# A change to a kernel

A Trainium2 kernel in Tile for eight cores. Each change is traced through the code before it is run; then its result is given, and at the end why.

## The inputs

From the reference program:

~~~python
kernel_name = 'mk_conv_attn_hybrid_d2_conv_nchw256_r4_20bed1'
~~~

The reference program's inputs, by name, type and shape, before any split over the cores:

~~~text
x: bfloat16 [8, 64, 16, 16]
L0_conv_w_reduce: bfloat16 [16, 64]
L0_conv_b_reduce: bfloat16 [16]
L0_conv_w_span: bfloat16 [144, 16]
L0_conv_b_span: bfloat16 [144]
L1_attn_att_w: bfloat16 [192]
L1_attn_z_w: bfloat16 [64, 128]
L1_attn_z_b: bfloat16 [64]
L1_attn_r_w: bfloat16 [64, 128]
L1_attn_r_b: bfloat16 [64]
L1_attn_f_w: bfloat16 [64, 128]
L1_attn_f_b: bfloat16 [64]
L1_ffn_router_w: bfloat16 [8, 64]
L1_ffn_w1: bfloat16 [8, 682, 64]
L1_ffn_w2: bfloat16 [8, 64, 682]
L1_ffn_w3: bfloat16 [8, 682, 64]
~~~

## The kernel

This version passes the check below.

~~~python
import numpy as np
import ml_dtypes
import concourse.bass as bass
from concourse import mybir
BF = mybir.dt.bfloat16
F32 = mybir.dt.float32
U32 = mybir.dt.uint32
ACT = mybir.ActivationFunctionType
OP = mybir.AluOpType
AX = mybir.AxisListType
H = 682
ORDER = ((0, 1, 2, 3, 4, 5), (0, 2, 1, 5, 3, 4), (0, 2, 1, 5, 3, 4), (2, 0, 1, 3, 4, 5))
J = 11
ALL = ("core_a", "core_b", "hbm")
def input_shard_spec():
    return {
        "x": (ALL, None, None, None),
        "L1_ffn_w1": (ALL, None, None),
        "L1_ffn_w2": (ALL, None, None),
        "L1_ffn_w3": (ALL, None, None),
    }
def _consts():
    ident = np.eye(128, dtype=np.float32)
    grp = np.zeros((128, 64))
    for g in range(16):
        grp[g, 4 * g:4 * g + 4] = 1.0
    cb = np.concatenate([ident, grp], 1).astype(ml_dtypes.bfloat16)
    avg = np.zeros((128, 128), np.float32)
    for p in range(128):
        for q in range(128):
            if (p % 64) // 2 == (q % 64) // 2:
                avg[p, q] = 1.0 / 512.0
    iot = np.tile(np.arange(8, dtype=np.float32), (128, 1))
    cf = np.concatenate([avg, iot], 1).astype(np.float32)
    return cb, cf
def kernel(tc, ins, outs):
    nc = tc.nc
    V, S, P, T, SY = nc.vector, nc.scalar, nc.gpsimd, nc.tensor, nc.sync
    out = outs[0]
    cb_np, cf_np = _consts()
    cb_d = nc.inline_tensor(cb_np, name="constb")
    cf_d = nc.inline_tensor(cf_np, name="constf")
    with tc.tile_pool(name="sb", bufs=1) as sb, \
            tc.tile_pool(name="wk", bufs=2) as wk, \
            tc.tile_pool(name="ps", bufs=1, space=bass.MemoryType.PSUM) as ps, \
            tc.manual_schedule():
        def pst(tag, shape, dt=F32, name=None):
            return ps.tile(shape, dt, name=name, tag=tag, bufs={"A": 2, "B": 2, "C": 1, "D": 1, "E": 1, "F": 1}[tag])
        def warm(tile, n):
            for _ in range(n):
                T.matmul(tile[:], wz[:, 0:128], wz[:], start=True, stop=True)
        x = ins["x"]
        xo = sb.tile([128, 128], BF, name="xo")
        xh = sb.tile([128, 32], BF, name="xh")
        cf = sb.tile([128, 136], F32, name="cf")
        cb = sb.tile([128, 192], BF, name="cb")
        wr2 = sb.tile([49, 128], BF, name="wr2")
        wspb = sb.tile([16, 9, 17], BF, name="wspb")
        bsp = sb.tile([16, 9], BF, name="bsp")
        brr = sb.tile([1, 49], BF, name="brr")
        ones = sb.tile([1, 128], BF, name="ones")
        epsr = sb.tile([1, 3], F32, name="epsr")
        onesf = sb.tile([1, 128], F32, name="onesf")
        aw = sb.tile([11, 64], BF, name="aw")
        zrf = sb.tile([64, 3, 128], BF, name="zrf")
        brow = sb.tile([128, 192], BF, name="brow")
        wn = sb.tile([62, 2, 11, 64], BF, name="wn")
        w2n = sb.tile([64, 704], BF, name="w2n")
        mineW = sb.tile([128, 6, 3, 64], BF, name="mineW")
        everyW = sb.tile([128, 3, 8, 2, 3, 64], BF, name="everyW")
        gp = sb.tile([128, 10, 18], BF, name="gp")
        mhalf = sb.tile([128, 2], F32, name="mhalf")
        pwarm = sb.tile([128, 2], F32, name="pwarm")
        wz = sb.tile([128, 256], BF, name="wz")
        WR = sb.tile([128, 49], BF, name="WR")
        WS = sb.tile([49, 9, 128], BF, name="WS")
        S.preload_act_table(ACT.Exp)
        V.memset(wz[:], 0.0)
        V.memset(wr2[:], 0.0)
        V.memset(brr[:], 1.0)
        V.memset(w2n[:, H:704], 0.0)
        V.memset(mhalf[:], -0.5)
        V.memset(epsr[:], 0.0)
        V.memset(epsr[:, 1:2], 1e-5)
        V.memset(onesf[:], 1.0)
        V.memset(ones[:], 1.0)
        V.memset(WS[:], 0.0)
        V.memset(gp[:], 0.0)
        V.memset(mineW[:, 0:5, 0:2, 62:64], 0.0)
        V.memset(mineW[:, 5, :, :], 0.0)
        xt = x[0, :, :, :].tensor
        ws_src = ins["L0_conv_w_span"][:, :]
        with nc.allow_non_contiguous_dma(reason="small weights"):
            SY.dma_start(out=xo[:], in_=x.rearrange("o c (h r) w -> o h c (r w)", h=2)[0])
            SY.dma_start(out=cf[:], in_=cf_d[:, :])
            SY.dma_start(out=wspb[:, :, 0:16], in_=bass.AP(ws_src.tensor, 0, [[144, 16], [16, 9], [1, 16]]))
            SY.dma_start(out=cb[:], in_=cb_d[:, :])
            SY.dma_start(out=wr2[0:16, 0:64], in_=ins["L0_conv_w_reduce"][:, :])
            SY.dma_start(out=wr2[32:48, 64:128], in_=ins["L0_conv_w_reduce"][:, :])
            SY.dma_start(out=xh[:], in_=bass.AP(xt, 112, [[0, 2], [256, 64], [1, 32]]))
            SY.dma_start(out=wn[:, 0], in_=ins["L1_ffn_w1"].rearrange("o (j p) c -> (o p) j c", j=J))
            SY.dma_start(out=wn[:, 1], in_=ins["L1_ffn_w3"].rearrange("o (j p) c -> (o p) j c", j=J))
            for i, nme in enumerate(("z", "r", "f")):
                SY.dma_start(out=zrf[:, i, :], in_=ins[f"L1_attn_{nme}_w"][:, :])
            for i in range(2):
                SY.dma_start(out=w2n[32 * i:32 * i + 32, 0:H],
                             in_=bass.AP(ins["L1_ffn_w2"][:, :, :].tensor, 2 * H * i, [[4 * H, 16], [H, 2], [1, H]]))
            P.dma_start(out=bsp[:], in_=ins["L0_conv_b_span"].rearrange("(g k) -> g k", k=9))
            P.dma_start(out=brr[:, 0:16], in_=ins["L0_conv_b_reduce"].rearrange("(p o) -> p o", p=1))
            P.dma_start(out=aw[0:3, :], in_=ins["L1_attn_att_w"].rearrange("(t f) -> t f", t=3))
            P.dma_start(out=aw[3:11, :], in_=ins["L1_ffn_router_w"][:, :])
        P.memset(pwarm[:], 1.0)
        P.tensor_tensor(pwarm[:], pwarm[:], mhalf[:], OP.pow)
        ident = cb[:, 0:128]
        egrp = cb[0:16, 128:192]
        avg = cf[:, 0:128]
        iota8 = cf[:, 128:136]
        P.tensor_copy(wspb[:, :, 16], bsp[:])
        P.tensor_copy(brr[:, 32:48], brr[:, 0:16])
        gst = pst("B", [128, 3], F32, name="gst")
        s12 = sb.tile([128, 3], F32, name="s12")
        sq = sb.tile([128, 128], BF, name="sq")
        V.tensor_reduce(s12[:, 0:1], xo[:], AX.X, OP.add)
        V.tensor_scalar(s12[:, 2:3], s12[:, 0:1], -1.0, None, OP.mult)
        S.activation(sq[:], xo[:], ACT.Square, accum_out=s12[:, 1:2])
        T.matmul(gst[:], onesf[:], epsr[:], start=True, stop=False)
        T.matmul(gst[:], avg, s12[:], start=False, stop=True)
        nv = sb.tile([128, 1], F32, name="nv")
        rstd = sb.tile([128, 1], F32, name="rstd")
        V.tensor_scalar(nv[:], gst[:, 0:1], gst[:, 2:3], gst[:, 1:2], OP.mult, OP.add)
        P.tensor_tensor(rstd[:], nv[:], mhalf[:, 0:1], OP.pow)
        with nc.allow_non_contiguous_dma(reason="small weights"):
            for i in range(3):
                P.dma_start(out=brow[:, 64 * i:64 * i + 64],
                            in_=bass.AP(ins[f"L1_attn_{'zrf'[i]}_b"][:].tensor, 0, [[0, 128], [1, 64]]))
        wsps = (pst("A", [49, 5, 64], F32, name="wsp0"), pst("A", [49, 4, 64], F32, name="wsp1"))
        for i, (k0, k1) in enumerate(((0, 5), (5, 9))):
            for k in range(k0, k1):
                for o in (0, 32):
                    T.matmul(wsps[i][o:o + 17, k - k0, :], wspb[:, k, :], egrp, start=True, stop=True)
            for h in range(2):
                o = slice(32 * h, 32 * h + 17)
                S.copy(WS[o, k0:k1, 64 * h:64 * h + 64], wsps[i][o, :, :])
        wrp = pst("C", [128, 49], BF, name="wrp")
        T.transpose(wrp[:], wr2[:], ident[0:49, 0:49])
        hidp = pst("B", [49, 128], F32, name="hidp")
        T.matmul(hidp[:], brr[:], ones[:], start=True, stop=False)
        V.tensor_scalar(gp[:, 1:9, 1:17], xo[:].rearrange("p (r w) -> p r w", w=16), gst[:, 0:1],
                        rstd[:, 0:1], OP.subtract, OP.mult)
        V.tensor_copy(WR[:], wrp[:])
        V.tensor_scalar(gp[0:64, 9, 1:17], xh[0:64, 16:32], gst[0:64, 0:1], rstd[0:64, 0:1],
                        OP.subtract, OP.mult)
        V.tensor_scalar(gp[64:128, 0, 1:17], xh[64:128, 0:16], gst[64:128, 0:1], rstd[64:128, 0:1],
                        OP.subtract, OP.mult)
        T.matmul(hidp[:].rearrange("p (r w) -> p r w", w=16), WR[:], gp[:, 1:9, 1:17],
                 start=False, stop=True)
        hid = sb.tile([49, 128], BF, name="hid")
        V.tensor_scalar(hid[:], hidp[:], 0.0, None, OP.max)
        prod = sb.tile([128, 9, 128], BF, name="prod")
        kms = sb.tile([128, 2, 8, 16], BF, name="kms")
        tps = pst("D", [128, 2, 64], F32, name="tps")
        tpf = tps[:].rearrange("p h c -> p (h c)")
        T.matmul(tpf, xo[:], ident, start=True, stop=False)
        def win(k0, n):
            i, j = divmod(k0, 3)
            g0 = gp[:, i:i + 8, j:j + 16]
            step = 1 if j + n <= 3 else 16
            return bass.AP(g0.tensor, g0.offset, [list(g0.ap[0]), [step, n], [18, 8], [1, 16]])
        groups = ((0, 2, "A", V), (7, 2, "F", P), (3, 2, "A", V), (2, 1, "B", V), (5, 2, "C", V))
        kmt = {}
        for k0, n, tag, eng in groups:
            km = pst(tag, [128, n, 8, 16], F32, name=f"km{k0}")
            kmt[k0] = km
            for j in range(n):
                T.matmul(km[:, j].rearrange("p r w -> p (r w)"), WS[:, k0 + j, :], hid[:],
                         start=True, stop=True)
        S.copy(kms[:], kmt[7][:])
        for k0, n, tag, eng in groups:
            eng.tensor_tensor(prod[:, k0:k0 + n, :].rearrange("p k (r w) -> p k r w", w=16),
                              kms[:] if eng is P else kmt[k0][:], win(k0, n), OP.mult)
        order = (0, 1, 3, 4, 2, 7, 8, 5, 6)
        for k in order:
            T.matmul(tpf, prod[:, k, :], ident, start=False, stop=(k == order[-1]))
        wtp = pst("F", [64, 2, 3, 64], BF, name="wtp")
        for a in range(2):
            for i in range(3):
                T.transpose(wtp[:, a, i, :], zrf[:, i, 64 * a:64 * a + 64], ident[0:64, 0:64])
        WT = sb.tile([64, 2, 192], BF, name="WT")
        awp = pst("B", [64, 11], BF, name="awp")
        T.transpose(awp[:], aw[:], ident[0:11, 0:11])
        awT = sb.tile([64, 11], F32, name="awT")
        rwT = sb.tile([64, 8], BF, name="rwT")
        S.copy(awT[:], awp[:])
        S.copy(rwT[:], awp[:, 3:11])
        w13p = pst("B", [128, 11, 64], BF, name="w13p")
        for j in range(J):
            for s in range(2):
                T.transpose(w13p[64 * s:64 * s + 64, j, 0:62], wn[:, s, j, :], ident[0:62, 0:62])
        S.copy(mineW[:, 0:5, 0:2, 0:62], w13p[:, 0:10, 0:62].rearrange("p (u a) f -> p u a f", a=2))
        S.copy(mineW[:, 5, 0, 0:62], w13p[:, 10, 0:62])
        w2p = pst("E", [128, 6, 64], BF, name="w2p")
        for j in range(J + 1):
            o = 62 * min(j, J - 1)
            T.transpose(w2p[64 * (j % 2):64 * (j % 2) + 64, j // 2, :], w2n[:, o:o + 64], ident[0:64, 0:64])
        l = sb.tile([128, 2, 64], BF, name="l")
        TH = sb.tile([128, 2, 256], F32, name="TH")
        st1 = sb.tile([128, 2, 9], F32, name="st1")
        st2 = sb.tile([128, 2, 9], F32, name="st2")
        for st in (st1, st2):
            P.memset(st[:, :, 6:9], 0.0)
            P.memset(st[:, :, 8:9], 64e-5)
        mv1 = sb.tile([128, 2, 2], F32, name="mv1")
        rs1 = sb.tile([128, 2], F32, name="rs1")
        V.bn_stats(st1[:, 0, 0:6], tps[:, 0, :])
        V.bn_stats(st1[:, 1, 0:6], tps[:, 1, :])
        V.bn_aggr(mv1[:, 0, :], st1[:, 0, :])
        V.bn_aggr(mv1[:, 1, :], st1[:, 1, :])
        V.tensor_copy(WT[:, :, 0:64], wtp[:, :, 0, :])
        V.tensor_scalar(WT[:, :, 64:192], wtp[:, :, 1:3, :].rearrange("p c a b -> p c (a b)"), 0.5, None, OP.mult)
        for h in range(2):
            P.tensor_tensor(rs1[:, h:h + 1], mv1[:, h, 1:2], mhalf[:, 0:1], OP.pow)
        for h in range(2):
            V.tensor_scalar(l[:, h, :], tps[:, h, :], mv1[:, h, 0:1], rs1[:, h:h + 1],
                            OP.subtract, OP.mult)
            if h == 0:
                V.tensor_copy(mineW[:, 0:5, 2, :], w2p[:, 0:5, :])
                P.tensor_scalar(brow[:, 64:192], brow[:, 64:192], 0.5, None, OP.mult)
        catT = sb.tile([64, 256], BF, name="catT")
        qT = sb.tile([64, 256], BF, name="qT")
        for h in range(2):
            ltA = pst("A", [64, 128], BF, name="ltA")
            ltB = pst("B", [64, 128], BF, name="ltB")
            T.transpose(ltA[:], l[:, h, :], ident)
            T.transpose(ltB[:], l[:, h, :], ident)
            V.tensor_scalar(qT[:, 128 * h:128 * h + 128], ltA[:], awT[:, 2:3], awT[:, 1:2],
                            OP.mult, OP.add)
            S.copy(catT[:, 128 * h:128 * h + 128], ltB[:])
        nmx = sb.tile([128, 2], F32, name="nmx")
        sm = sb.tile([128, 2], F32, name="sm")
        rc = sb.tile([128, 2], F32, name="rc")
        Pm = sb.tile([128, 2, 256], BF, name="Pm")
        PT = sb.tile([128, 2, 2, 128], BF, name="PT")
        U = sb.tile([128, 2, 192], BF, name="U")
        gpre = sb.tile([128, 2, 192], F32, name="gpre")
        m2 = sb.tile([128, 2, 128], F32, name="m2")
        ms = sb.tile([128, 2, 64], F32, name="ms")
        t2 = sb.tile([128, 2, 64], F32, name="t2")
        def f_ug(h):
            for a, dst in enumerate((gs, us)):
                T.matmul(dst[:, h, :], catT[:, 128 * h:128 * h + 128], WT[:, a, :], start=True, stop=True)
        gs = pst("C", [128, 2, 192], F32, name="gs")
        us = pst("F", [128, 2, 192], F32, name="us")
        g1 = sb.tile([128, 2, 192], F32, name="g1")
        def f_g1(h):
            if h == 1:
                V.tensor_copy(U[:, h], us[:, h])
            V.tensor_tensor(g1[:, h], gs[:, h], brow[:], OP.add)
            if h == 0:
                S.copy(U[:, h], us[:, h])
        f_ug(0)
        f_g1(0)
        scs = []
        for it in range(2):
            scs.append(pst("AB"[it], [128, 256], F32, name="sc"))
            T.matmul(scs[it][:], qT[:, 128 * it:128 * it + 128], catT[:], start=True, stop=True)
        f_ug(1)
        S.copy(mineW[0:64, 5, 1, :], w2p[0:64, 5, :])
        S.copy(mineW[64:128, 5, 2, :], w2p[64:128, 5, :])
        P.tensor_copy(TH[:, :, 0:64], l[:])
        with tc.collective(replica_groups=[list(range(8))], shared_outs=[everyW[:]], sems=3) as cc:
            for g, recv in enumerate(cc.sems):
                cc.remote_dma_broadcast_einops(everyW[:, g], mineW[:, 2 * g:2 * g + 2], remote_sem=recv,
                                               repeat="R p u a f -> S p R u a f")
            for g, recv in enumerate(cc.sems):
                cc.wait_inc(recv, 16, acquire=[everyW[:, g]])
        for it in range(2):
            V.tensor_reduce(nmx[:, it:it + 1], scs[it][:], AX.X, OP.max, negate=True)
        f_g1(1)
        ptps = []
        for it in range(2):
            S.activation(Pm[:, it, :], scs[it][:], ACT.Exp, bias=nmx[:, it:it + 1],
                         accum_out=sm[:, it:it + 1])
            ptp = pst("AB"[it], [128, 2, 128], BF, name="ptp")
            for jt in range(2):
                T.transpose(ptp[:, jt, :], Pm[:, it, 128 * jt:128 * jt + 128], ident)
            V.tensor_copy(PT[:, it], ptp[:])
            V.reciprocal(rc[:, it:it + 1], sm[:, it:it + 1])
        for it in range(2):
            g2 = pst("AB"[it], [128, 192], F32, name="g2")
            for jt in range(2):
                T.matmul(g2[:], PT[:, it, jt, :], U[:, jt, :], start=(jt == 0), stop=(jt == 1))
            V.scalar_tensor_tensor(gpre[:, it, :], g2[:], rc[:, it:it + 1], g1[:, it, :], OP.mult, OP.add)
            S.activation(TH[:, it, 64:256], gpre[:, it, :], ACT.Tanh)
        S.preload_act_table(ACT.Silu)
        mv2 = sb.tile([128, 2, 2], F32, name="mv2")
        rs2 = sb.tile([128, 2], F32, name="rs2")
        n = sb.tile([128, 2, 64], BF, name="n")
        wt0 = pst("E", [128, 256], F32, name="wt0")
        warm(wt0, 14)
        def f_m2(h):
            V.scalar_tensor_tensor(m2[:, h, :], TH[:, h, 128:256], 1.0, TH[:, h, 0:128], OP.add, OP.mult)
        def f_ms(h):
            V.tensor_tensor(ms[:, h, :], m2[:, h, 0:64], m2[:, h, 64:128], OP.add)
        def f_t2(h):
            V.scalar_tensor_tensor(t2[:, h, :], ms[:, h, :], 0.5, tps[:, h, :], OP.mult, OP.add)
        def f_bn(h):
            V.bn_stats(st2[:, h, 0:6], t2[:, h, :])
        def f_ag(h):
            V.bn_aggr(mv2[:, h, :], st2[:, h, :])
            P.tensor_tensor(rs2[:, h:h + 1], mv2[:, h, 1:2], mhalf[:, 0:1], OP.pow)
        for f, h in ((f_m2, 0), (f_ms, 0), (f_m2, 1), (f_t2, 0), (f_ms, 1), (f_bn, 0), (f_ag, 0),
                     (f_t2, 1), (f_bn, 1), (f_ag, 1)):
            f(h)
        for h in range(2):
            V.tensor_scalar(n[:, h, :], t2[:, h, :], mv2[:, h, 0:1], rs2[:, h:h + 1],
                            OP.subtract, OP.mult)
        nT = sb.tile([128, 256], BF, name="nT")
        for h in range(2):
            ntp = pst("CF"[h], [128, 128], BF, name="ntp")
            for o in (0, 64):
                T.transpose(ntp[o:o + 64, :], n[:, h, :], ident)
            if h == 0:
                warm(wt0, 2)
            (V.tensor_copy if h == 1 else S.copy)(nT[:, 128 * h:128 * h + 128], ntp[:])
        res = sb.tile([128, 2, 64], F32, name="res")
        t2s = sb.tile([128, 2, 2, 64], BF, name="t2s")
        for h in range(2):
            P.tensor_copy(res[:, h].rearrange("p (i a q) -> p i a q", i=2, q=2),
                          t2[:, h].rearrange("p (a i q) -> p i a q", i=2, q=2))
        def emit_residual(ep):
            for o in range(2):
                P.tensor_tensor(res[:], res[:], ye[:, ep, :, o], OP.add)
            if ep == 1:
                P.tensor_copy(t2s[:, 0], res[:])
                P.tensor_tensor(t2s[:, 1], res[:], t2s[:, 0], OP.subtract)
        ye = sb.tile([128, 4, 2, 2, 64], BF, name="ye")
        chunks = []
        for ep in range(4):
            chunks += [(ep, d) for d in ORDER[ep]]
        NCH = len(chunks)
        hhs = {}
        ys = {}
        late = []
        mults = {}
        h1t = [pst(t, [128, 2, 256], F32, name="h1") for t in "AAE"]
        h3t = [pst(t, [128, 2, 256], F32, name="h3") for t in "BBDF"]
        def emit_h(c):
            ep, d = chunks[c]
            w = 2 if d < 5 else 1
            h1 = h1t[c % 3]
            h3 = h3t[c % 4 if c < 23 else 0]
            sl = wk.tile([128, 2, 256], BF, name="sl", bufs=NCH)
            hh = wk.tile([128, 2, 256], BF, name="hh", bufs=NCH)
            hhs[c] = hh
            toks = (slice(0, 128), slice(128, 256)) if c == 0 else (slice(0, 256),)
            banks = [(h1t[2], h3t[2]), (h1, h3)][-len(toks):]
            for tk, (h1, h3) in zip(toks, banks):
                for o in range(2):
                    e = 2 * ep + o
                    for s, hp in ((0, h1), (1, h3)):
                        r = slice(64 * s, 64 * s + 64)
                        if w == 2:
                            T.matmul(hp[:, o, tk], everyW[r, d // 2, e, d % 2, 0:2, :].rearrange("p a b -> p (a b)"),
                                     nT[r, tk], start=True, stop=True)
                        else:
                            T.matmul(hp[64 * o:64 * o + 64, 0, tk], everyW[r, 2, e, 1, 0, :], nT[r, tk],
                                     start=True, stop=True)
                S.activation(sl[:, 0:w, tk], h1[:, 0:w, tk], ACT.Silu)
            while late:
                late.pop()()
            def copy_and_multiply():
                h3s = wk.tile([128, 2, 256], BF, name="h3s", bufs=4)
                S.copy(h3s[:], h3[:])
                P.tensor_tensor(hh[:], sl[:], h3s[:], OP.mult)
            def multiply():
                for tk, (_, h3) in zip(toks, banks):
                    V.tensor_tensor(hh[:, 0:w, tk], sl[:, 0:w, tk], h3[:, 0:w, tk], OP.mult)
            if pooled(c):
                late.append(copy_and_multiply)
            else:
                mults[c] = multiply
        def pooled(c):
            return chunks[c][1] == 2 and chunks[c][0] > 0
        pend = list(range(NCH))
        counts = {}
        yys = {}
        stores = []
        def emit_ys(now, limit):
            for c in list(pend):
                if limit and c // 6 == pend[0] // 6 and now >= max(c + (6 if pooled(c) else 4), c // 6 * 6 + 6):
                    pend.remove(c)
                    emit_y(c)
                    limit -= 1
        def emit_y(c):
            ep, d = chunks[c]
            k = counts.get(ep, 0)
            counts[ep] = k + 1
            if k == 0:
                if ep < 3:
                    yy = pst("C", [128, 2, 2, 64], F32, name="y")
                    yys[ep] = yy
                    ys[ep] = (yy[:, 0], yy[:, 1])
                else:
                    ys[ep] = (pst("C", [128, 2, 64], F32, name="yl")[:],
                              h3t[3][:, 0, 0:128].rearrange("p (o f) -> p o f", o=2))
            y = ys[ep]
            hh = hhs[c]
            for h in range(2):
                for o in range(2):
                    e = 2 * ep + o
                    wsl = everyW[:, d // 2, e, d % 2, 2 if d < 5 else 1 + o, :]
                    T.matmul(y[h][:, o, :], hh[:, o if d < 5 else 0, 128 * h:128 * h + 128], wsl,
                             start=(k == 0 and (h == 0 or ep == 3) and o == 0), stop=(k == 5), skip_group_check=True)
            if k == 5 and ep < 3:
                stores.append(lambda: V.tensor_tensor(ye[:, ep], yys[ep][:], bc(gt[:, 0, 2 * ep:2 * ep + 1], [[8, 2], [1, 2], [0, 64]]), OP.mult))
        def emit_acc(eps, halves=(0, 1)):
            for h in halves:
                o_ = accs[h]
                for ep in eps:
                    for o in range(2):
                        T.matmul(o_, ye[:, ep, h, o, :], dgl[:, o, :] if (ep, h) == (3, 1) else ident,
                                 start=(ep == 2 and o == 0), stop=(ep == 3 and o == 1),
                                 skip_group_check=True)
                    if ep == 2:
                        for part in range(2):
                            T.matmul(o_, t2s[:, part, h, :], ident, start=False, stop=False,
                                     skip_group_check=True)
        vs = sb.tile([128, 2, 8], F32, name="vs")
        ix = sb.tile([128, 2, 8], U32, name="ix")
        ls = sb.tile([128, 2, 8], F32, name="ls")
        ixf = sb.tile([128, 2, 8], F32, name="ixf")
        dv = sb.tile([128, 2, 8], F32, name="dv")
        et = sb.tile([128, 2, 8], F32, name="et")
        e1 = sb.tile([128, 2, 8], F32, name="e1")
        e2 = sb.tile([128, 2, 8], F32, name="e2")
        ss = sb.tile([128, 2], F32, name="ss")
        den = sb.tile([128, 2], F32, name="den")
        gg = sb.tile([128, 2, 2], F32, name="gg")
        ga = sb.tile([128, 2, 8], F32, name="ga")
        gb = sb.tile([128, 2, 8], F32, name="gb")
        gt = sb.tile([128, 2, 8], F32, name="gt")
        eq = sb.tile([128, 2, 2, 8], F32, name="eq")
        def bc(ap, dims):
            return bass.AP(ap.tensor, ap.offset, [list(ap.ap[0])] + dims)
        def router_0():
            lg = pst("C", [128, 2, 8], F32, name="lg")
            for h in range(2):
                T.matmul(lg[:, h, :], nT[0:64, 128 * h:128 * h + 128], rwT[:], start=True, stop=True)
            S.copy(ls[:], lg[:])
        def router_1():
            for h in range(2):
                V.max(vs[:, h, :], ls[:, h, :])
            for h in range(2):
                V.max_index(ix[:, h, :], vs[:, h, :], ls[:, h, :])
            P.tensor_tensor(dv[:], vs[:], bc(vs[:], [[8, 2], [0, 8]]), OP.subtract)
            P.tensor_copy(ixf[:, :, 0:2], ix[:, :, 0:2])
        def router_2():
            S.activation(et[:], dv[:], ACT.Tanh, scale=0.5)
            P.tensor_scalar(e1[:], et[:], -1.0, 1.0, OP.mult, OP.add)
            P.tensor_scalar(e2[:], et[:], 1.0, None, OP.add)
            V.tensor_tensor(eq[:], bc(iota8, [[0, 2], [0, 2], [1, 8]]), bc(ixf[:], [[1, 2], [8, 2], [0, 8]]),
                            OP.is_equal)
        def router_3():
            V.reciprocal(e1[:], e1[:])
            P.tensor_tensor(e1[:], e1[:], e2[:], OP.mult)
        def router_4():
            V.tensor_reduce(ss[:], e1[:], AX.X, OP.add)
            P.tensor_scalar(den[:], ss[:], 1e-9, None, OP.mult)
            P.tensor_tensor(den[:], den[:], e1[:, :, 0], OP.add)
            P.tensor_tensor(den[:], den[:], e1[:, :, 1], OP.add)
        def router_5():
            V.reciprocal(den[:], den[:])
            P.tensor_tensor(gg[:], e1[:, :, 0:2], bc(den[:], [[1, 2], [0, 2]]), OP.mult)
            P.tensor_tensor(eq[:], eq[:], bc(gg[:], [[1, 2], [2, 2], [0, 8]]), OP.mult)
            P.tensor_tensor(gt[:], eq[:, 0], eq[:, 1], OP.add)
        dgl = sb.tile([128, 2, 128], BF, name="dgl")
        Y_STEPS = {8: 3, 10: 3, 12: 2, 14: 3, 15: 3, 17: 3, 18: 2, 19: 3, 21: 3}
        for c in range(NCH + 3):
            if c == NCH - 1:
                mults.pop(c - 3)()
                accs = (h1t[0][0:64, 0, 0:128], h3t[1][0:64, 0, 0:128])
                emit_acc((2,), (0,))
            if c < NCH:
                emit_h(c)
            if c == 0:
                router_0()
            for m in sorted(mults):
                if m <= c - min(3, max(0, c - 6)):
                    mults.pop(m)()
                    while stores:
                        stores.pop()()
                        if c < 20:
                            emit_residual(0 if c < 14 else 1)
            for f, at in ((router_1, 0), (router_2, 2), (router_3, 3), (router_4, 4), (router_5, 6)):
                if at == c:
                    f()
            if c in Y_STEPS:
                emit_ys(c, Y_STEPS[c])
            if c == 11:
                for o in range(2):
                    P.tensor_scalar(dgl[:, o, :], ident, gt[:, 1, 6 + o:7 + o], None, OP.mult)
            if c == NCH - 1:
                for q in (19, 20, 18):
                    emit_y(q)
                mults.pop(21)()
                emit_acc((2,), (1,))
        for c in (21, 22, 23):
            emit_y(c)
        mine = sb.tile([64, 256], BF, name="mine")
        V.tensor_tensor(ye[:, 3, 0], ys[3][0], bc(gt[:, 0, 6:7], [[1, 2], [0, 64]]), OP.mult)
        S.copy(ye[:, 3, 1], ys[3][1])
        emit_acc((3,))
        V.tensor_copy(mine[:, 0:128], accs[0])
        S.copy(mine[:, 128:256], accs[1])
        every = sb.tile([128, 2, 512], BF, name="every")
        with tc.collective(replica_groups=[list(range(8))], shared_outs=[every[:]], sems=2) as cc:
            for i, recv in enumerate(cc.sems):
                cc.remote_dma_broadcast_einops(every[:, i, :], mine[32 * i:32 * i + 32, :], remote_sem=recv,
                                               repeat="R (a b) f -> S (R a) (b f)", sizes={"a": 16, "b": 2})
            for i, recv in enumerate(cc.sems):
                cc.wait_inc(recv, 16, acquire=[every[:, i, :]])
                SY.dma_start(out=out.rearrange("b (a i q) h w -> (b a) i (q h w)", a=16, i=2)[:, i],
                             in_=every[:, i, :])
~~~

## The check

Each version is built for the chip and then run in the instruction-level simulator with its race detector on. The run must end, and the outputs must be finite and agree with the reference within bounds. A version can fail by a data race, a semaphore race, a deadlock, NaN or inf, wrong values, a read of memory that it has not written, or a refusal by the build. The simulator fills memory that was never written with NaN and refuses most reads of bytes that still belong to an earlier tile. Tile gives a tile its slot at its first write; tiles of one tag take their slots in the order in which the code first writes them, while other ready work may be reordered; a deadlock over slots is found when the kernel is built.

## Change 1, to the kernel above

~~~diff
--- before.py
+++ after.py
@@ -385,6 +385,7 @@
         counts = {}
         yys = {}
         stores = []
+        yes_done = [0]
         def emit_ys(now, limit):
             for c in list(pend):
                 if limit and c // 6 == pend[0] // 6 and now >= max(c + (6 if pooled(c) else 4), c // 6 * 6 + 6):
@@ -474,7 +475,8 @@
             P.tensor_tensor(eq[:], eq[:], bc(gg[:], [[1, 2], [2, 2], [0, 8]]), OP.mult)
             P.tensor_tensor(gt[:], eq[:, 0], eq[:, 1], OP.add)
         dgl = sb.tile([128, 2, 128], BF, name="dgl")
-        Y_STEPS = {8: 3, 10: 3, 12: 2, 14: 3, 15: 3, 17: 3, 18: 2, 19: 3, 21: 3}
+        Y_STEPS = {8: 3, 9: 3, 12: 2, 14: 3, 15: 3, 17: 3, 18: 2, 19: 3, 21: 3, 23: 3}
+        YE_STEPS = (11, 17, 23)
         for c in range(NCH + 3):
             if c == NCH - 1:
                 mults.pop(c - 3)()
@@ -487,7 +489,8 @@
             for m in sorted(mults):
                 if m <= c - min(3, max(0, c - 6)):
                     mults.pop(m)()
-                    while stores:
+                    if stores and c >= YE_STEPS[yes_done[0]]:
+                        yes_done[0] += 1
                         stores.pop()()
                         if c < 20:
                             emit_residual(0 if c < 14 else 1)
~~~

### Trace

1. The hunks.
- Hunk 1 adds `yes_done = [0]`, a Python list used only during tracing.
- Hunk 2 changes `Y_STEPS`: key 10 becomes 9, and `23: 3` is new. It moves `emit_y` calls, which write PSUM tag "C". It also adds `YE_STEPS = (11, 17, 23)`.
- Hunk 3 replaces `while stores:` by `if stores and c >= YE_STEPS[yes_done[0]]:`. It decides when the store lambdas (read `yys[ep]`, write `ye[:, ep]`) are traced.

2. Hunk 2, key 9. `emit_ys` needs `now >= max(c + 4, c // 6 * 6 + 6)`, or `c + 6` if pooled. At 8, chunks 0, 1 and 2 pass (limit 6 each). At 9, chunks 3, 4 and 5 need 7, 8 and 9, so all three pass. Is `hhs[5]` written by then? At c=5 the mult loop takes `m <= 5 - 0`, so multiply 5 is already traced. That closes it. The ep 0 store is appended at c=9.

3. Hunk 2, key 23. `pend` then holds 18 to 23. Each needs at least `c // 6 * 6 + 6` = 24, so nothing is emitted and nothing is duplicated with the explicit `for q in (19, 20, 18)`. This key is inert.

4. Mult pops up to c=22 that can flush a store, with `m <= c - 3` from c=9 on: c=11 pops 8, 12 pops 9, 13 pops 10, 14 pops 11, 15 pops 12, 17 pops 14, 18 pops 15, 19 pops 16, 20 pops 17, 22 pops 19. Chunks 7, 13 and 18 are pooled and never enter `mults`, so c=10, 16 and 21 pop nothing.

5. Hunk 3, first trip. The ep 0 store is pending since c=9, and c=11 pops 8. `11 >= YE_STEPS[0]` holds, so the store and `emit_residual(0)` are traced. Before the change this also happened at c=11.

6. Middle trip. Ep 1: c=12 emits 6 and 8, c=14 emits 7, 9 and 10, c=15 emits 11, which appends the store after that trip's mult loop. c=17 pops 14 and `17 >= 17` holds. The store and `emit_residual(1)` follow, as before.

7. Last trip. Ep 2: c=18 emits 12 and 14, c=19 emits 13 and 15, c=21 emits 16 and 17, appending the store. At c=22 multiply 19 is popped, but `22 >= 23` is false. The store, formerly traced here, is skipped.

8. Does c=23 trace it in time? At the top, `mults.pop(c - 3)()` takes 20 directly, outside the flush loop. The loop then wants `m <= 20`, while `mults` holds 21, 22 and 23. No flush occurs. `mults.pop(21)()` is also direct. At c=24, `m <= 21` finds none. At c=25 multiply 22 is popped and the store is traced at last, with `yes_done[0]` = 2 as a valid index.

9. What consumes ep 2 before c=25? `emit_acc((2,), (0,))` at the top of c=23 and `emit_acc((2,), (1,))` at its end both read `ye[:, 2, h, o, :]`. The only writer of `ye[:, 2]` is the late store, so both read bytes nobody has written.

10. What happens to tag "C"? It has `"C": 1`. At c=23, `emit_y(19)` has k=0 for ep 3 and calls `pst("C", [128, 2, 64], F32, name="yl")`. Its first matmul needs the slot of `yys[2]`, which is released only after all its accessors, the c=25 store among them.

11. Can the store run ahead of that matmul? It sits on VectorE and reads `yys[2]`, finished by TensorE at c=21. But it writes `ye[:, 2]`, and `emit_acc((2,), (1,))`, traced earlier, reads `ye[:, 2, 1]`. The store must therefore wait for those TensorE reads. They are traced after `emit_y(19)` on TensorE, and `tc.manual_schedule()` is in force. The Trainium skill's PSUM page says MATMULs start and complete in program order. So `emit_y(19)` waits for the slot, the slot for the store, the store for `emit_acc`, and `emit_acc` stands behind `emit_y(19)`. The cycle is closed.

12. Could reordering break it? `emit_acc((2,), (1,))` needs multiply 21's read of `h3t[1]`, but not `yl`, so a scheduler free to move it could avoid the cycle. Then the unwritten `ye[:, 2]` would be read instead. The manual schedule points to traced order.

13. Weighing. Two faults come from the skipped flush at c=22: the slot cycle on tag "C", met at build time, and the reads of unwritten `ye[:, 2]`, met only in the run. The forecast is a deadlock found by the build, with the unwritten read as the alternative if the matmuls are reordered.

Verdict before the run: it deadlocks (chance of passing: 2 in 100).

### Result

The version deadlocked.

~~~text
concourse.bass_interp.DeadlockException: Deadlock detected!
Tile yl_783 (needed by I-784, InstMatmult from kernel.py::413) is waiting for a slot of tag 'C' of pool 'ps' (bufs=1); all of that tag's slots are held by y_712.
If the tiles on a line above must be live at the same time, raise bufs= for their tag or give some of them another tag.
Core 0, ins I-785, InstMatmult from kernel.py::413 deadlocked waiting for instruction I-784, InstMatmult from kernel.py::413 to start in instruction I-785
Core 0, ins I-786, InstMatmult from kernel.py::413 deadlocked waiting for instruction I-785, InstMatmult from kernel.py::413 to start in instruction I-786
Core 0, ins I-790, InstMatmult from kernel.py::413 deadlocked waiting for instruction I-789, InstMatmult from kernels/tile_own_9
~~~

## Trying a fix

Steps 7, 10 and 11 found this: `yl_783` is the tile named "yl", `y_712` is `yys[2]` in the single slot of tag 'C', and I-784 is the first matmul of `emit_y(19)`. The third entry of `YE_STEPS` must admit the flush at c=22.

~~~diff
--- before.py
+++ after.py
@@ -477,5 +477,5 @@
         dgl = sb.tile([128, 2, 128], BF, name="dgl")
         Y_STEPS = {8: 3, 9: 3, 12: 2, 14: 3, 15: 3, 17: 3, 18: 2, 19: 3, 21: 3, 23: 3}
-        YE_STEPS = (11, 17, 23)
+        YE_STEPS = (11, 17, 22)
         for c in range(NCH + 3):
             if c == NCH - 1:
~~~

At c=22 multiply 19 is popped, so the last store reads `yys[2]` and writes `ye[:, 2]` before `emit_y(19)` and both ep 2 calls of `emit_acc`. After it `stores` is empty, so index 3 is never evaluated. The only remaining difference in traced order is chunks 3 to 5 at c=9; multiply 5 is traced at c=5, and the slot of tag C already holds their tile. Little risk remains. Chance of passing: 96 in 100.

The patched version passed the check.

The run confirms the forecast: with the store traced at c=22 the version passes, though it was not run on a chip. The patch cures the fault. It gives up the later ep 2 store, and the gates now fall on the trips that flushed before the change, so key 9 alone still alters the traced order. A flush beside `mults.pop(c - 3)()`, before `emit_acc((2,), (0,))`, could have kept c=23. `23: 3` stays inert.

## Why change 1 failed

The rule, from the message and the settled slot behaviour, is that a one-slot tag frees only after the old tile's last accessor, and a next tile whose matmuls that accessor must itself wait behind can never start. Before the change `while stores:` had no index to reach, so the ep 2 store was traced with multiply 19, ahead of both its readers and the next tile of the tag.

On a chip. The build stops while the instructions are being ordered, so no program exists and nothing reaches a chip.

The trace in hindsight. Steps 7 and 8 decided it: the skipped flush at c=22 and no gate passed before c=25. Step 10 turned that into the wait for the slot, and step 11 closed that wait into a cycle. The recount agrees with the pops of 8 at c=11, 14 at c=17 and 19 at c=22, and with the ep 2 append at c=21.

Step 12 left open a reordering that avoids the cycle, on a guess about the scheduler; the result settles it for this build. The second fault, reads of `ye[:, 2]` before its writer, was never shown by a run. The patched version does not have it, since its store at c=22 precedes both reads.

To carry over. When a change gates deferred stores on a loop index, list the trips on which the gate is actually visited, and check that each store is traced before its readers. If it is traced after the first write of the next tile of its one-slot tag, check also that it waits for nothing that stands behind that write.
